# A change to a kernel

A Trainium2 kernel in Tile. Each change is traced through the code before it is run; then its result is given, and at the end why.

## The inputs

From the reference program:

~~~python
kernel_name = 'mk_adj_preln_d2_adj_512_3f3451'
def setup_inputs(seed: int = 0):
    np.random.seed(seed)
    _w = jnp.asarray
    def _rec_inputs():
        import jax
        import jax.numpy as jnp
        _gk = jax.random.key(seed)
        x = -0.0002928 + 1 * jax.random.normal(jax.random.fold_in(_gk, 1), (32, 512, 512), jnp.float32)
        _a = jax.random.bernoulli(jax.random.fold_in(_gk, 2), 0.0078125, (512, 512))
        _af = _a.astype(jnp.float32)
        adj = _af
        return x, adj
    x, adj = _rec_inputs()
    def _L0_gnn_setup():
        import jax, jax.numpy as jnp
        import numpy as np
        B, N, D, H = (4, 2048, 512, 8)
        HD = D // H
        key = jax.random.key(seed)
        ks = jax.random.split(key, 10)
        x = jax.random.normal(ks[0], (B, N, D), dtype=jnp.float32)
        adj = (jax.random.uniform(ks[1], (N, N)) < 0.1).astype(jnp.float32)
        s = 1.0 / np.sqrt(D)
        Wq = jax.random.normal(ks[2], (D, D), dtype=jnp.float32) * s
        Wk = jax.random.normal(ks[3], (D, D), dtype=jnp.float32) * s
        Wv = jax.random.normal(ks[4], (D, D), dtype=jnp.float32) * s
        Wo = jax.random.normal(ks[5], (D, D), dtype=jnp.float32) * s
        bq = jnp.zeros((D,), jnp.float32)
        bk = jnp.zeros((D,), jnp.float32)
        bv = jnp.zeros((D,), jnp.float32)
        bo = jnp.zeros((D,), jnp.float32)
        return {'x': x, 'adj': adj, 'Wq': Wq, 'bq': bq, 'Wk': Wk, 'bk': bk, 'Wv': Wv, 'bv': bv, 'Wo': Wo, 'bo': bo}
    _L0_gnn_all = _L0_gnn_setup()
    _L0_gnn_in = {k: v for k, v in _L0_gnn_all.items() if k in ('Wq', 'bq', 'Wk', 'bk', 'Wv', 'bv', 'Wo', 'bo', )}
    del _L0_gnn_all
    def _L1_gnn_setup():
        import jax, jax.numpy as jnp
        import numpy as np
        ALPHA = 0.2
        key = jax.random.key(seed)
        k0, k1, k2, k3 = jax.random.split(key, 4)
        B, N, C, F = (64, 1024, 512, 512)
        x = jax.random.normal(k0, (B, N, C), dtype=jnp.float32)
        W = jax.random.normal(k1, (C, F), dtype=jnp.float32) * (1.414 / np.sqrt(C + F))
        a = jax.random.normal(k2, (2 * F, 1), dtype=jnp.float32) * (1.414 / np.sqrt(2 * F + 1))
        beta = jnp.ones((1,), dtype=jnp.float32)
        mask = (jax.random.uniform(k3, (N, N)) < 0.3).astype(jnp.float32)
        return {'x': x, 'W': W, 'a': a, 'beta': beta, 'mask': mask}
    _L1_gnn_all = _L1_gnn_setup()
    _L1_gnn_in = {k: v for k, v in _L1_gnn_all.items() if k in ('W', 'a', 'beta', )}
    del _L1_gnn_all
    return {
        "x": x,
        "adj": adj,
        "L0_gnn_Wq": _L0_gnn_in["Wq"],
        "L0_gnn_bq": _L0_gnn_in["bq"],
        "L0_gnn_Wk": _L0_gnn_in["Wk"],
        "L0_gnn_bk": _L0_gnn_in["bk"],
        "L0_gnn_Wv": _L0_gnn_in["Wv"],
        "L0_gnn_bv": _L0_gnn_in["bv"],
        "L0_gnn_Wo": _L0_gnn_in["Wo"],
        "L0_gnn_bo": _L0_gnn_in["bo"],
        "L1_gnn_W": _L1_gnn_in["W"],
        "L1_gnn_a": _L1_gnn_in["a"],
        "L1_gnn_beta": _L1_gnn_in["beta"],
    }
~~~

## The kernel

This version passes the check below. Parts that the changes do not touch are left out, as marked.

~~~python
from contextlib import ExitStack
import concourse.bass as bass
import concourse.tile as tile
from concourse import mybir
from concourse.bass import ts
from concourse.masks import make_identity
from concourse._compat import with_exitstack
F32 = mybir.dt.float32
BF16 = mybir.dt.bfloat16
I32 = mybir.dt.int32
U8 = mybir.dt.uint8
AF = mybir.ActivationFunctionType
ALU = mybir.AluOpType
AX = mybir.AxisListType
BY_HAND = {
    mybir.EngineType.PE, mybir.EngineType.DVE, mybir.EngineType.Pool, mybir.EngineType.Activation,
}
P = 128
HD = 64
NEG = -1e9
EPS = 1e-5
ALPHA = 0.2
VS = 2.0 ** 60
RMAX = 2.0 ** 60
H = 256
A11, A12, NA22, S1, S2, S3, S4 = range(7)
GAP = (13.0, 26.0, 14.0, 24.0)
GAPS = {0: (14.0, 1.0, 4.0, 24.0), 1: (12.0, 12.0, 2.0, 14.0)}
LAST_GAPS = (3.0, 14.0, 12.0, 3.0)
def product(nc, out, lhsT, rhs, start=True, stop=True, onto=False):
    for s in range(0, out.shape[0], HD):
        nc.tensor.matmul(
            out[s : s + HD], lhsT[:, s : s + HD], rhs, start=start, stop=stop, skip_group_check=onto
        )
def bcast_rows(ap, n):
    return bass.AP(tensor=ap.tensor, offset=ap.offset, ap=[[0, P], [1, n]])
# ... lines 37 to 54 left out
):
    nc = tc.nc
    B, N, D = x.shape
    T = N // P
    C = D // P
    NP = D // P
    const = ctx.enter_context(tc.tile_pool(name="const", bufs=1))
    def ctile(shape, name, dt=F32):
        return const.tile(shape, dt, name=name, tag=name)
    wq, wk, wv, wo, w1 = (ctile([P, 7, 2, H], n) for n in ("wq", "wk", "wv", "wo", "w1"))
# ... lines 65 to 89 left out
    dram = ctx.enter_context(tc.tile_pool(name="dram", bufs=2, space=bass.MemoryType.DRAM))
    def as_row(dst, col, name, mix=False):
        d = dram.tile([N], F32, name=f"row_{name}", tag="row")
        if mix:
            nc.sync.dma_start(d.rearrange("(p t) -> p t", t=T), col)
        else:
            nc.sync.dma_start(d.rearrange("(t p) -> p t", p=P), col, allow_slow_non_contiguous=True)
        nc.sync.dma_start(dst, d.unsqueeze(0).to_broadcast([P, N]))
    def mixed(ap):
        return ap.rearrange("p (q t) -> p t q", t=T)
# ... lines 100 to 102 left out
    work = fast.enter_context(tc.tile_pool(name="work", bufs=2))
    psum = fast.enter_context(tc.tile_pool(name="psum", bufs=1, space=bass.MemoryType.PSUM))
    def wtile(shape, name, tag, bufs, dt=F32):
        return work.tile(shape, dt, name=name, tag=tag, bufs=bufs)
    clock = {"pe": 0.0, "dve": 0.0}
    at_ends = [True]
    spare, ends = [], []
    def run_spare(i):
        _, ready, cost, fn, _ = spare.pop(i)
        clock["dve"] = max(clock["dve"], ready) + cost
        fn()
    def pe(us):
        clock["pe"] += us
        till = clock["pe"] + (1.0 if at_ends[0] else 0.4)
        while True:
            due = [i for i, (_, t, _) in enumerate(ends) if t <= till]
            fits = [
                (by, i) for i, (_, t, cost, _, by) in enumerate(spare)
                if max(clock["dve"], t) + cost <= till
            ]
            if due:
                ends.pop(due[0])[2]()
            elif fits:
                run_spare(min(fits)[1])
            else:
                return
    def dve(us):
        clock["dve"] = max(clock["dve"], clock["pe"]) + us
    def later(key, wait, by, cost, fn):
        now = max(clock["dve"], clock["pe"])
        spare.append((key, now + wait, cost, fn, now + by))
    def then(key, fn, wait=0.0):
        ends.append((key, clock["dve"] + wait, fn))
    def need(key):
        waits = at_ends[0] and key not in ("e", "es") and any(e[0] == key for e in spare + ends)
        run_all(key)
        if waits:
            clock["pe"] = max(clock["pe"], clock["dve"])
    def run_all(key):
        while True:
            mine = [i for i, e in enumerate(ends) if e[0] == key]
            todo = [i for i, e in enumerate(spare) if e[0] == key]
            if mine:
                ends.pop(mine[0])[2]()
            elif todo:
                run_spare(todo[0])
            else:
                return
    adj_sb = []
    adj_b = wtile([P, T, N], "adj_b", "oP", 3, BF16)
    def load_adj():
        for t in range(T):
            r = wtile([P, N], f"adj_{t}", "at", 4)
            nc.sync.dma_start(r, adj[ts(t, P), :])
            adj_sb.append(r)
    def turn_adj(k):
        p = psum.tile([P, N], F32, name=f"pa_{k}", tag=("po", "pd", "s")[k % 3])
        for t in range(T):
            nc.tensor.transpose(p[:, ts(t, P)], adj_sb[t][:, ts(k, P)], ident)
        nc.scalar.copy(adj_b[:, k, :], p)
        pe(0.5)
    def edges():
        one = wtile([P, P], "one", "rd", 1, BF16)
        nc.vector.memset(one, 1.0)
        p = psum.tile([P, N], F32, name="pe8", tag="pd")
        for k in range(T):
            nc.tensor.matmul(p, one, adj_b[:, k, :], start=k == 0, stop=k == T - 1)
        nc.vector.tensor_scalar(edge8, p, 0.0, HD ** -0.5, op0=ALU.not_equal, op1=ALU.mult)
    def masks():
        def mask(k):
            nc.vector.scalar_tensor_tensor(
                maskT[:, k, :], edge8, HD ** 0.5, adj_b[:, k, :], op0=ALU.mult, op1=ALU.subtract
            )
        def keep(k):
            nc.vector.tensor_copy(mixed(adjT[:, k, :]), adj_b[:, k, :].rearrange("p (t q) -> p t q", t=T))
        def other(t):
            sq = wtile([P, N], f"sq_{t}", "y", 3)
            nc.vector.scalar_tensor_tensor(sq, adj_sb[t], -1.0, adj_sb[t], op0=ALU.add, op1=ALU.mult)
            nc.vector.tensor_reduce(
                bad[:, t : t + 1], sq, axis=AX.X, op=ALU.max, apply_absolute_value=True
            )
        for k in range(T):
            mask(k)
            dve(0.75)
            later("bad", 40.0, 200.0, 0.75, lambda k=k: keep(k))
        for t in range(T):
            later("bad", 60.0, 200.0, 1.35, lambda t=t: other(t))
    def load_blocks(w, ap, name, queue):
        a21 = wtile([P, 2, H], f"a21_{name}", "hn", 4)
        for dst, r, c in ((w[:, A11], 0, 0), (w[:, NA22], 1, 1), (a21, 0, 1), (w[:, A12], 1, 0)):
            queue.dma_start(dst, ap[ts(r, H), ts(c, H)].rearrange("(c p) f -> p c f", p=P))
        return a21
    def combine(eng, w, a21, scale=None):
        if scale is not None:
            for t in (w[:, A11], w[:, A12], w[:, NA22], a21):
                eng.tensor_scalar(t, t, scale, 1.0, op0=ALU.mult, op1=ALU.mult)
        combine_first(eng, w, a21)
        combine_rest(eng, w, a21)
    def combine_first(eng, w, a21):
        eng.tensor_tensor(w[:, S1], a21, w[:, NA22], op=ALU.add)
    def combine_rest(eng, w, a21):
        eng.tensor_tensor(w[:, S2], w[:, S1], w[:, A11], op=ALU.subtract)
        eng.tensor_tensor(w[:, S3], w[:, A11], a21, op=ALU.subtract)
        eng.tensor_tensor(w[:, S4], w[:, A12], w[:, S2], op=ALU.subtract)
        eng.tensor_scalar(w[:, NA22], w[:, NA22], -1.0, 1.0, op0=ALU.mult, op1=ALU.mult)
    def value_row(a21, bvr):
        p = psum.tile([P, D], F32, name="pc", tag="x")
        for c in range(C):
            for o, blocks in enumerate(((wo[:, A11], wo[:, A12]), (a21, wo[:, NA22]))):
                product(
                    nc, p[:, ts(o, H)], bvr[:, c, :], blocks[c // 2][:, c % 2, :],
                    start=c == 0 and o == 0, stop=c == C - 1 and o == 1,
                )
        nc.vector.tensor_add(c_row, c_row, p)
        combine(nc.gpsimd, wo, a21)
    def row_constants():
        wa2 = wtile([P, 2, C, 2], "wa2", "wa2", 1)
        wa = wtile([P, 2, C], "wa", "wa", 1)
        def dot(g, c, o, ar):
            blocks = ((w1[:, A11], w1[:, A12]), (aw, w1[:, NA22]))
            scr = wtile([P, H], f"scr_{g}_{c}_{o}", "y", 3)
            nc.vector.tensor_tensor_reduce(
                scr, blocks[o][c // 2][:, c % 2, :], ar[:, ts(o, H)], 1.0, 0.0,
                op0=ALU.mult, op1=ALU.add, accum_out=wa2[:, g, c, o : o + 1],
            )
            if c == C - 1 and o == 1:
                nc.vector.tensor_tensor(wa[:, g, :], wa2[:, g, :, 0], wa2[:, g, :, 1], op=ALU.add)
                as_row((wa1_r, wa2_r)[g], wa[:, g, :], f"wa{g}")
                if g == 1:
                    combine(nc.gpsimd, w1, aw)
        for g in range(2):
            ar = wtile([P, D], f"a_{g}", ("s1", "as")[g], 1)
            nc.sync.dma_start(ar, bass.AP(tensor=a.tensor, offset=a.offset + g * D, ap=[[0, P], [1, D]]))
            for c in range(C):
                for o in range(2):
                    later("wa", 40.0, 75.0, 0.5, lambda g=g, c=c, o=o, ar=ar: dot(g, c, o, ar))
    def stats(src, name, mv):
        st = wtile([P, 6], f"st_{name}", "st", 4)
        nc.vector.bn_stats(st, src)
        nc.vector.bn_aggr(mv, st)
    def root(rstd, mv):
        nc.vector.tensor_scalar_add(rstd, mv[:, :, 1], EPS)
        nc.gpsimd.tensor_tensor(rstd, rstd, mhalf[:, : rstd.shape[1]], op=ALU.pow)
    def load(b):
        xs = []
        for t in range(T):
            r = wtile([P, D], f"x_{b}_{t}", "x", 4)
            (nc.scalar if b == 0 and t % 2 else nc.sync).dma_start(r, x[b, ts(t, P), :])
            xs.append(r)
        return xs
    def norm0(b, xs, wait=30.0, more=10.0):
        mv = wtile([P, T, 2], f"mv0_{b}", "mv0", 2)
        rstd = wtile([P, T], f"rs0_{b}", "rs0", 2)
        def first(t):
            stats(xs[t], f"a{b}_{t}", mv[:, t, :])
            n = T if b else 2
            if (t + 1) % n == 0:
                root(rstd[:, t + 1 - n : t + 1], mv[:, t + 1 - n : t + 1, :])
                for u in range(t + 1 - n, t + 1):
                    later(("x", b), more, more + 5.0, 0.55, lambda u=u: second(u))
        def second(t):
            nc.vector.tensor_scalar(
                xs[t], xs[t], mv[:, t, 0:1], rstd[:, t : t + 1], op0=ALU.subtract, op1=ALU.mult
            )
        for t in range(T):
            later(("x", b), wait, wait + 20.0, 0.95, lambda t=t: first(t))
    def pair(b, name, p, tag, bufs):
        return wtile([P, 2, N], f"{name}_{b}_{p}", tag, bufs)
    def block(pairs, k):
        i, j = divmod(k, 2)
        return pairs[i][:, :, ts(j, H)]
    def combos(b, name, pairs):
        b11, b12, b21, b22 = (block(pairs, k) for k in range(4))
        t2, t3 = (wtile([P, 2, H], f"{name}{i}_{b}", "T", 5) for i in (2, 3))
        nc.gpsimd.tensor_tensor(t3, b22, b12, op=ALU.subtract)
        nc.gpsimd.tensor_tensor(b12, b12, b11, op=ALU.subtract)
        nc.gpsimd.tensor_tensor(t2, b22, b12, op=ALU.subtract)
        return {"b11": b11, "b21": b21, "b22": b22, "t1": b12, "t2": t2, "t3": t3}
    def first_combo(b, name, pair0, eng):
        t1 = wtile([P, 2, H], f"{name}1_{b}", "T", 5)
        eng.tensor_tensor(t1, pair0[:, :, H:], pair0[:, :, :H], op=ALU.subtract)
        return t1
    def other_combos(b, name, pairs, t1):
        b11, b12, b21, b22 = (block(pairs, k) for k in range(4))
        t2, t3 = (wtile([P, 2, H], f"{name}{i}_{b}", "T", 5) for i in (2, 3))
        nc.gpsimd.tensor_tensor(t2, b22, t1, op=ALU.subtract)
        nc.gpsimd.tensor_tensor(t3, b22, b12, op=ALU.subtract)
        return {"b11": b11, "b21": b21, "b22": b22, "t1": t1, "t2": t2, "t3": t3}
    def fourth(b, name, B):
        B["t4"] = wtile([P, 2, H], f"{name}4_{b}", "T", 5)
        nc.gpsimd.tensor_tensor(B["t4"], B["t2"], B["b21"], op=ALU.subtract)
    def turn(b, st):
        xs = st["x"]
        need(("x", b))
        h = [pair(b, "hT", i, "hP", 2) for i in range(2)]
        def turned(p, c):
            for t in range(T):
                nc.tensor.transpose(p[:, ts(t, P)], xs[t][:, ts(c, P)], ident)
        def second(c, tag):
            p = psum.tile([P, 1 if c == 2 else 2, N], F32, name=f"pn{c}_{b}", tag=tag)[:, 0, :]
            turned(p, c)
            nc.scalar.activation(h[1][:, c - 2, :], p, AF.Relu)
        def first():
            p = psum.tile([P, 2, N], F32, name=f"pn0_{b}", tag="s")
            for c in range(2):
                turned(p[:, c, :], c)
            nc.scalar.activation(h[0], p, AF.Relu)
        if b:
            second(2, "po")
        first()
        if not b:
            second(2, "po")
        second(3, "qz")
        pe(2.4)
        st["h"] = h
    def seven(name, w, B, tokens, one, two, scale=1.0, more=None):
        def times(p, a, bl, start, onto=False):
            for m in range(2):
                for c in range(2):
                    wb, hb = w[:, a, c, :], B[bl][:, c, :]
                    lhsT, rhs = (hb, wb) if tokens else (wb, hb)
                    product(
                        nc, p[:, ts(m, H)], lhsT[:, ts(m, P)], rhs,
                        start=start and m == 0 and c == 0, stop=m == 1 and c == 1, onto=onto,
                    )
            pe(1.73)
        def tile1(tag):
            return psum.tile([P, N], F32, name=f"{tag}_{name}", tag=tag)
        x_ = tile1("x")
        times(x_, A11, "b11", True)
        y_ = tile1("y")
        nc.scalar.copy(y_, x_)
        yield
        qz = psum.tile([P, 2, N], F32, name=f"qz_{name}", tag="qz")
        z_ = qz[:, 1, :]
        times(qz[:, 0, :], S1, "t1", True)
        q_ = wtile([P, N], f"q5_{name}", "q5", 1)
        nc.scalar.activation(q_, qz[:, 0, :], AF.Copy, scale=scale)
        if more:
            more(q_)
        yield
        times(y_, S2, "t2", False, onto=True)
        nc.scalar.copy(z_, y_)
        yield
        times(x_, A12, "b21", False, onto=True)
        one(0, 0, x_)
        yield
        times(z_, S3, "t3", False, onto=True)
        two(1, 1, z_, q_)
        yield
        times(y_, S4, "b22", False, onto=True)
        two(0, 1, y_, q_)
        yield
        times(z_, NA22, "t4", False, onto=True)
        one(1, 0, z_)
    def halves(p):
        return p[:, 0:H], p[:, H:]
    def proj_q(b, st):
        q = st["qT"] = [wtile([P, N], f"qT_{b}_{f}", "qT", 4) for f in range(C)]
        def one(i, k, p):
            for m, ph in enumerate(halves(p)):
                f = 2 * i + m
                nc.vector.scalar_tensor_tensor(
                    q[f][:, ts(k, H)], ph, bq_c[:, f : f + 1], edge8[:, ts(k, H)],
                    op0=ALU.add, op1=ALU.mult,
                )
                dve(0.4)
        def two(i, k, p, r):
            for m, (ph, rh) in enumerate(zip(halves(p), halves(r))):
                f = 2 * i + m
                qh = q[f][:, ts(k, H)]
                nc.vector.scalar_tensor_tensor(
                    qh, ph, bq_c[:, f : f + 1], rh, op0=ALU.add, op1=ALU.add
                )
                dve(0.4)
                nc.gpsimd.tensor_tensor(qh, qh, edge8[:, ts(k, H)], op=ALU.mult)
        return seven(f"q{b}", wq, st["hT"], False, one, two)
    def proj_k(b, st):
        kT = st["kT"] = [wtile([P, N], f"kT_{b}_{f}", "kT", 4) for f in range(C)]
        def one(i, k, p):
            for m, ph in enumerate(halves(p)):
                f = 2 * i + m
                nc.scalar.activation(
                    kT[f][:, ts(k, H)], ph, AF.Identity, bias=bk_c[:, f : f + 1]
                )
        def two(i, k, p, r):
            for m, (ph, rh) in enumerate(zip(halves(p), halves(r))):
                f = 2 * i + m
                nc.vector.scalar_tensor_tensor(
                    kT[f][:, ts(k, H)], ph, bk_c[:, f : f + 1], rh, op0=ALU.add, op1=ALU.add
                )
                dve(0.4)
        return seven(f"k{b}", wk, st["hT"], False, one, two)
    def quarter(p):
        return p.rearrange("p (t f) -> p t f", t=2)
    def proj_v(b, st):
        v = st["v"] = [pair(b, "v", i, "vP", 2) for i in range(2)]
        def one(i, k, p):
            nc.scalar.copy(v[k][:, :, ts(i, H)], quarter(p))
        def two(i, k, p, r):
            nc.vector.tensor_tensor(v[k][:, :, ts(i, H)], quarter(p), quarter(r), op=ALU.add)
            dve(0.75)
        return seven(f"v{b}", wv, st["hT"], True, one, two)
    held, finished = [], set()
    def release():
        while held:
            held.pop(0)()
    def gap(b, j):
        return (LAST_GAPS if b == B - 1 else GAPS.get(b, GAP))[j]
    def scores(b, j, k, st, tag):
        if tag == "xy":
            ps = [psum.tile([P, N], F32, name=f"ps{s}_{b}_{j}_{k}", tag=tag[s]) for s in range(2)]
        else:
            p = psum.tile([P, 2, N], F32, name=f"ps_{b}_{j}_{k}", tag=tag)
            ps = [p[:, s, :] for s in range(2)]
        for s in range(2):
            rows = slice(s * HD, (s + 1) * HD)
            nc.tensor.matmul(
                ps[s], st["kT"][j][rows, ts(k, P)], st["qT"][j][rows, :], start=True, stop=True
            )
        pe(0.87)
# ... lines 424 to 430 left out
        else:
# ... lines 432 to 434 left out
            dve(1.2)
        st["e"][j].append(e)
        early = (b, j) == (0, 1)
        def total(k, e):
            if k == 1:
                st["es"][j] = wtile([P, 2, N], f"es_{b}_{j}", "es", 1)
            one, es = (st["e"][j][0] if k == 1 else st["es"][j]), st["es"][j]
            (nc.gpsimd if early else nc.vector).tensor_tensor(es, one, e, op=ALU.add)
        def rest():
            nc.scalar.activation(e, e, AF.Exp)
            if k and early:
                total(k, e)
            elif k:
                held.append(lambda: later(
                    "es", 2.2 if k < T - 1 and b > 1 else 1.2, gap(b, j) - 6.0 + k, 1.9 if j == 2 and b > 1 else 1.2,
                    lambda: total(k, e)
                ))
                if b > 1 or ((b, j - 1) if j else (b - 1, NP - 1)) in finished or (b, j) == (0, 0):
                    release()
        if k < T - 1:
            rest()
        else:
            then("e", rest)
    def values(b, j, st):
        need("e")
        need("es")
        po = st["po"] = psum.tile([P, N], F32, name=f"po_{b}_{j}", tag="po")
        e, v = st["e"][j], st["v"]
        for k in range(T):
            for s in range(2):
                nc.tensor.matmul(
                    po[s * HD : (s + 1) * HD, :],
                    v[k // 2][:, k % 2, (2 * j + s) * HD : (2 * j + s + 1) * HD],
                    e[k][:, s, :], start=k == 0, stop=k == T - 1,
                )
        pe(3.5)
        if j % 2 == 0:
            st["o"].append(pair(b, "oT", j // 2, "oP", 3))
        nc.scalar.copy(st["o"][j // 2][:, j % 2, :], po)
    def finish(b, j, st):
        need("rd")
        if (b, j) == (B - 1, NP - 1):
            return finish_last(b, j, st)
        pd = psum.tile([P, N], F32, name=f"pd_{b}_{j}", tag="pd")[:, :H]
        for s in range(2):
            for k in range(2):
                r = (2 * s + k) * 32
                nc.tensor.matmul(
                    pd[r : r + 32, :], ones[:, :32], st["es"][j][:, s, ts(k, H)], start=True, stop=True
                )
        pe(0.55)
        o = st["o"][j // 2][:, j % 2, :]
        rd = wtile([P, N], f"rd_{b}_{j}", "rd", 1)
        rq = rd[:, :H]
        def divide():
            nc.vector.reciprocal(rq, pd)
            then("rd", spread)
        def spread():
            d = dram.tile([2, N], F32, name=f"rd_{b}_{j}", tag="rd")
            nc.scalar.activation(pd, rq, AF.Copy, accum_out=rsum[:, b, j : j + 1])
            nc.scalar.dma_start(d.rearrange("s (k q) -> (s k) q", k=2), rq[0:P:32, :])
            for s in range(2):
                nc.sync.dma_start(rd[s * HD : (s + 1) * HD, :], d[s : s + 1, :].to_broadcast([HD, N]))
            then("rd", lambda: nc.gpsimd.tensor_tensor(o, o, rd, op=ALU.mult), 6.0)
        finished.add((b, j))
        release()
        later("rd", 0.0, gap(b, (j + 1) % NP) - 4.0 if (b, j) != (0, NP - 1) else 0.0, 1.7, divide)
    def finish_last(b, j, st):
        pd = psum.tile([P, N], F32, name=f"pd_{b}_{j}", tag="pd")
        for s in range(2):
            nc.tensor.matmul(
                pd[s * HD : (s + 1) * HD, :], ones[:, :HD], st["es"][j][:, s, :], start=True, stop=True
            )
        pe(0.95)
        o = st["o"][j // 2][:, j % 2, :]
        def divide(k):
            nc.vector.reciprocal(pd[:, ts(k, H)], pd[:, ts(k, H)])
            if k:
                nc.vector.tensor_tensor(o, o, pd, op=ALU.mult)
        finished.add((b, j))
        st["largest"] = lambda: nc.scalar.activation(
            pd, pd, AF.Copy, accum_out=rsum[:, b, j : j + 1]
        )
        for k in range(2):
            later("rd", 0.0, 0.0, 1.7 + 0.7 * k, lambda k=k: divide(k))
    def residual(b, st, i, tag="x1", bufs=3):
        if tag == "x":
            rs = [wtile([P, 1, D], f"x1_{b}_{i}_{t}", tag, bufs) for t in range(2)]
        else:
            rs = [pair(b, "x1", i, tag, bufs)]
        n = 2 // len(rs)
        for u, r in enumerate(rs):
            nc.sync.dma_start(
                r, x[b, ts(i * len(rs) + u, n * P), :].rearrange("(t p) f -> p t f", p=P)
            )
            for t in range(n):
                nc.gpsimd.tensor_tensor(r[:, t, :], r[:, t, :], c_row, op=ALU.add)
        st["x1"].append(rs)
    def x1_of(st, t):
        rs = st["x1"][t // 2]
        return rs[t % 2][:, 0, :] if len(rs) > 1 else rs[0][:, t % 2, :]
    def out_proj(b, st):
        x1 = st["x1"]
        st["mv"] = wtile([P, T, 2], f"mv1_{b}", "mv1", 2)
        st["s12"] = wtile([P, 2, T], f"s12_{b}", "s12", 2)
        st["hn"] = [None] * T
        def parts(k, i, p):
            n = 2 // len(x1[k])
            for u, r in enumerate(x1[k]):
                yield r[:, :, ts(i, H)], quarter(p)[:, u * n : (u + 1) * n, :]
        def add(i, k, p):
            for r, p_ in parts(k, i, p):
                nc.vector.scalar_tensor_tensor(r, p_, 1.0 / VS, r, op0=ALU.mult, op1=ALU.add)
                dve(0.75 if len(x1[k]) == 1 else 0.45)
        def one(i, k, p):
            add(i, k, p)
            if i == 1:
                norm1(b, st, (0, 1))
        def two(i, k, p, r):
            add(i, k, p)
            if i == 0:
                norm1(b, st, (2, 3))
        def more(q_):
            def share(i):
                for r, q in parts(1, i, q_):
                    nc.gpsimd.tensor_tensor(r, r, q, op=ALU.add)
            share(1)
            st["share"] = lambda: share(0)
        return seven(f"w{b}", wo, st["oT"], True, one, two, 1.0 / VS, more)
    def norm1(b, st, rows):
        key = ("hn", b)
        mv = st["mv"][:, rows[0] : rows[-1] + 1, :]
        rstd = wtile([P, 2], f"rs1_{b}_{rows[0]}", "rs1", 2)
        def first(i):
            t = rows[i]
            stats(x1_of(st, t), f"b{b}_{t}", mv[:, i, :])
            if i:
                root(rstd, mv)
                later(key, 2.5, 6.0, 0.4, second)
        def second():
            nb = wtile([P, 2], f"nb_{b}_{rows[0]}", "nb", 2)
            nc.vector.scalar_tensor_tensor(nb, mv[:, :, 0], -1.0, rstd, op0=ALU.mult, op1=ALU.mult)
            def rest(i):
                t = rows[i]
                hn = wtile([P, D], f"hn_{b}_{t}", "hn" if b < B - 1 else "kT", 4)
                nc.scalar.activation(
                    hn, x1_of(st, t), AF.Relu,
                    bias=nb[:, i : i + 1], scale=rstd[:, i : i + 1],
                )
                st["hn"][t] = hn
                for g, r in ((0, wa1_r), (1, wa2_r)):
                    later(key, 1.2, 10.0, 0.8, lambda t=t, g=g, r=r: third(t, g, r))
            for i in range(2):
                then(key, lambda i=i: rest(i), 1.8 * i)
        def third(t, g, r):
            scr = wtile([P, D], f"scr_{b}_{t}_{g}", "y", 3)
            nc.vector.tensor_tensor_reduce(
                scr, st["hn"][t], r, 1.0, 0.0, op0=ALU.mult, op1=ALU.add,
                accum_out=st["s12"][:, g, t : t + 1],
            )
            st["dots"] += 1
            if st["dots"] == 2 * T:
                logits(b, st)
        for i in range(2):
            later(key, 0.0, 6.0, 0.95, lambda i=i: first(i))
    def logits(b, st):
        need("bad")
        s12 = st["s12"]
        row = wtile([P, N], f"s1_{b}", "s1", 1)
        as_row(row, s12[:, 0, :], f"s1_{b}", mix=True)
        def start(k):
            z = wtile([P, N], f"at_{b}_{k}", "at" if b < B - 1 else "qT", 4)
            nc.vector.scalar_tensor_tensor(
                z, row, s12[:, 1, k : k + 1], adjT[:, k, :], op0=ALU.add, op1=ALU.mult
            )
            nc.vector.scalar_tensor_tensor(z, z, ALPHA, z, op0=ALU.mult, op1=ALU.max)
            st["at"].append(z)
            def rest():
                nc.scalar.activation(z, z, AF.Exp)
                if k:
                    later(("at", b), 1.0, 8.0, 0.75, total)
            def total():
                if k == 1:
                    st["as"] = wtile([P, N], f"as_{b}", "as", 1)
                nc.vector.tensor_tensor(st["as"], st["at"][0] if k == 1 else st["as"], z, op=ALU.add)
            then(("at", b), rest)
        for k in range(T):
            later(("at", b), 4.5, 20.0, 1.5, lambda k=k: start(k))
    def diagonal(b, st):
        need(("hn", b))
        need(("at", b))
        pd = psum.tile([P, T, HD], F32, name=f"pe_{b}", tag="x")
        for t in range(T):
            product(nc, pd[:, t, :], mixed(st["as"])[:, t, :], ones[:, :HD], start=True, stop=True)
        pe(0.25)
        bd = wtile([P, T], f"bd_{b}", "bd", 2)
        nc.vector.tensor_scalar(bd, pd[:, :, 0], beta_b, 1.0, op0=ALU.mult, op1=ALU.mult)
        for k in range(T):
            d = mixed(st["at"][k])[:, k, :]
            nc.vector.scalar_tensor_tensor(d, ident, bd[:, k : k + 1], d, op0=ALU.mult, op1=ALU.add)
        rd = wtile([P, T], f"rd1_{b}", "rd1", 2)
        nc.vector.reciprocal(rd, pd[:, :, 0])
        st["rd1"] = rd
        dve(3.0)
        nc.vector.tensor_tensor(dmax[:, 0, :], dmax[:, 0, :], pd[:, :, 0], op=ALU.max)
        nc.vector.scalar_tensor_tensor(fin, st["mv"], 0.0, fin, op0=ALU.mult, op1=ALU.add)
        nc.vector.tensor_tensor(dmax[:, 1, :], dmax[:, 1, :], rd, op=ALU.max)
    def gather(b, c, st):
        p = psum.tile([P, N], F32, name=f"pg_{b}_{c}", tag="xy"[c % 2])
        for k in range(T):
            product(
                nc, p, st["hn"][k][:, ts(c, P)], st["at"][k], start=k == 0, stop=k == T - 1
            )
        pe(3.43)
        if c % 2 == 0:
            st["g"].append(pair(b, "gT", c // 2, "hP", 2))
        g = st["g"][c // 2][:, c % 2, :]
        nc.scalar.copy(g.rearrange("p (t q) -> p t q", t=T), mixed(p))
    def final(b, st):
        x1, r = st["x1"], st["rd1"]
        def elu(i, k, s):
            y = wtile([P, N], f"y_{b}_{i}_{k}", "y", 3)
            for t in range(2):
                nc.scalar.activation(
                    y[:, ts(t, H)], s[:, ts(t, H)], AF.Exp, scale=r[:, 2 * k + t : 2 * k + t + 1]
                )
            nc.vector.tensor_scalar(y, y, 1.0, -1.0, op0=ALU.min, op1=ALU.add)
            for t in range(2):
                nc.vector.scalar_tensor_tensor(
                    y[:, ts(t, H)], s[:, ts(t, H)], r[:, 2 * k + t : 2 * k + t + 1], y[:, ts(t, H)],
                    op0=ALU.mult, op1=ALU.max,
                )
            dve(2.0)
            n = 2 // len(x1[k])
            for u, x_ in enumerate(x1[k]):
                yu = quarter(y)[:, u * n : (u + 1) * n, :]
                (nc.vector if b == B - 2 else nc.gpsimd).tensor_tensor(
                    yu, yu, x_[:, :, ts(i, H)], op=ALU.add
                )
            nc.sync.dma_start(
                out[b, ts(k, H), ts(i, H)].rearrange("(t p) f -> p t f", p=P), quarter(y)
            )
        def one(i, k, p):
            elu(i, k, p)
        def two(i, k, p, q):
            s = p if i == 0 else wtile([P, N], f"yq_{b}_{i}_{k}", "y", 3)
            nc.vector.tensor_tensor(s, p, q, op=ALU.add)
            dve(0.75)
            elu(i, k, s)
        return seven(f"y{b}", w1, st["gB"], True, one, two)
    states = {}
    def new_state(b):
        states[b] = {
            "x": load(b), "e": [[] for _ in range(NP)], "es": {}, "o": [], "x1": [], "at": [], "g": [],
            "dots": 0,
        }
        norm0(b, states[b]["x"], *((70.0, 4.0) if b > 2 else (20.0, 4.0) if b > 1 else (6.0, 2.0)))
    def unit(b, j):
        s = states.get(b)
        done = (b, j - 1) if j else (b - 1, NP - 1)
        if done[0] in states:
            values(*done, states[done[0]])
        if s is not None and j < NP:
            for k, tag in enumerate(("s", "xy", "qz", "s")):
                scores(b, j, k, s, tag)
    def denominators(b, j):
        done = (b, j - 1) if j else (b - 1, NP - 1)
        if done[0] in states:
            finish(*done, states[done[0]])
    def step(b):
        cur, nxt = states.get(b), states.get(b + 1)
        prev, old = states.get(b - 1), states.get(b - 2)
        def run(pieces):
            for _ in pieces:
                pass
        def V():
            run(proj_v(b, cur))
        def G(cs=range(C)):
            for c in cs:
                gather(b - 2, c, old)
        def first_y(g):
            states[g]["pieces"] = final(g, states[g])
            next(states[g]["pieces"])
        def y_(g):
            first_y(g)
            more_y(g)
        def more_y(g):
            st = states[g]
            for _ in range(2):
                next(st["pieces"])
            B = st["gB"]
            B["t4"] = B["t2"]
            nc.gpsimd.tensor_tensor(B["t4"], B["t2"], B["b21"], op=ALU.subtract)
        def z_(g):
            run(states[g]["pieces"])
        def Y():
            y_(b - 2)
            z_(b - 2)
        def most_of_y():
            y_(b - 2)
            run_all(("at", b - 1))
            for _ in range(3):
                next(old["pieces"])
        def X():
            old["gB"] = combos(b - 2, "vT", old["g"])
        def G1():
            G((0, 1))
            t1 = first_combo(b - 2, "vT", old["g"][0], nc.gpsimd)
            G((2, 3))
            old["gB"] = other_combos(b - 2, "vT", old["g"], t1)
        def turned():
            turn(b + 1, nxt)
            if b + 2 < B:
                new_state(b + 2)
        def W():
            most_of_w()
            run(prev["pieces"])
        def most_of_w():
            need("wa")
            fourth(b - 1, "uT", prev["oT"])
            prev["pieces"] = out_proj(b - 1, prev)
            for k in range(6):
                next(prev["pieces"])
                if k == 1:
                    prev["share"]()
                elif k == 2 and b == B:
                    run_all(("at", b - 2))
        def H_():
            nxt["hT"] = combos(b + 1, "tT", nxt["h"])
        def K():
            fourth(b + 1, "tT", nxt["hT"])
            run(proj_k(b + 1, nxt))
        def U():
            need("rd")
            if b == B:
                prev["oT"] = other_combos(b - 1, "uT", prev["o"], prev["t1"])
            else:
                prev["oT"] = combos(b - 1, "uT", prev["o"])
        def M():
            pieces = out_proj(b - 1, prev)
            for _ in range(3):
                next(pieces)
            fourth(b - 1, "uT", prev["oT"])
            prev["share"]()
            run(pieces)
        def T1():
            cur["t1"] = first_combo(b, "uT", cur["o"][0], nc.gpsimd)
        parts = {
            "V": V, "D": lambda: diagonal(b - 2, old), "G": G, "Y": Y, "N": turned, "W": W,
            "y": lambda: y_(b - 3), "z": lambda: z_(b - 3), "X": X, "M": M, "g": G1,
            "K": K, "U": U, "H": H_, "r": lambda: residual(b - 1, prev, 0),
            "t": T1, "n": lambda: run_all(("hn", b - 1)), "J": judge,
            "R": lambda: residual(b - 1, prev, 1, *{B: ("e", 4), B - 1: ("x", 4)}.get(b, ())),
            "Q": lambda: run(proj_q(b + 1, nxt)),
            "p": lambda: first_y(b - 3), "q": lambda: more_y(b - 3), "v": lambda: prev["largest"](),
            "m": lambda: run_all(("hn", b - 2)),
            "i": most_of_w, "l": lambda: run(prev["pieces"]),
            "P": most_of_y, "E": lambda: diagonal(b - 1, prev), "S": lambda: z_(b - 2),
            "f": lambda: residual(b, cur, 0, "x", 4),
            "c": lambda: value_row(ao, bvr), "w": row_constants,
        }
        order = {
            0: "0.V1.NH2c.3wK.Q", 1: "0.VUrR1.W2.NH3K.Q", B - 1: "0.VDU1.rRGX2.W3.ft",
            B: "0p.qmURzviDlngPES", B + 1: "gJY",
        }.get(b, "0.VDU1.rgY2.RMNH3.KQ")
        unit_ = 0
        at_ends[0] = b < 2 or b >= B - 1
        for part in order:
            if part.isdigit():
                unit_ = int(part)
                unit(b, unit_)
            elif part == ".":
                denominators(b, unit_)
            else:
                parts[part]()
        states.pop(b - 3, None)
    def judge():
        ok = wtile([P, T, 6], "ok", "ok", 1)
# ... lines 813 to 816 left out
        nc.vector.tensor_scalar(ok[:, :, 4], bad, 0.0, 1.0, op0=ALU.is_equal, op1=ALU.mult)
        rm = wtile([P, NP], "rm", "rm", 1)
        nc.vector.tensor_reduce(rm, rsum.rearrange("p b j -> p j b"), axis=AX.X, op=ALU.max)
        nc.vector.tensor_scalar(ok[:, :, 5], rm, RMAX, 1.0, op0=ALU.is_le, op1=ALU.mult)
        okm = wtile([P, 1], "okm", "okm", 1)
        nc.vector.tensor_reduce(okm, ok, axis=AX.XY, op=ALU.min)
        p = psum.tile([1, 1], F32, name="pok", tag="s")
        nc.tensor.matmul(p, okm, ones[:, 0:1], start=True, stop=True)
        nc.vector.tensor_scalar(flag, p, P - 0.5, 1.0, op0=ALU.is_lt, op1=ALU.mult)
    with tc.manual_schedule(engines=BY_HAND):
# ... lines 827 to 832 left out
        y_ = psum.tile([P, N], F32, name="y_first", tag="y")
        qz = psum.tile([P, 2, N], F32, name="qz_first", tag="qz")
        for _ in range(4):
            for p in (y_, qz[:, 0, :], qz[:, 1, :]):
                for t in range(T):
                    product(nc, p[:, ts(t, P)], ones, ident, start=t == 0, stop=t == T - 1)
        need(("x", 0))
        combine_first(nc.vector, wk, ak)
        turn(0, states[0])
# ... lines 842 to 846 left out
        combine(nc.gpsimd, wq, aq)
        for i, _ in enumerate(proj_k(0, states[0])):
            if 0 < i < T + 1:
                turn_adj(i - 1)
        av = load_blocks(wv, Wv, "v", nc.sync)
        new_state(1)
        ao = load_blocks(wo, Wo, "o", nc.sync)
        aw = load_blocks(w1, W, "w1", nc.sync)
        edges()
        masks()
        combine(nc.gpsimd, wv, av, VS)
        for _ in proj_q(0, states[0]):
            pass
# ... lines 860 to 864 left out
    with tc.If(again > 0):
        general_path(
            tc, x, adj, out, beta_b, ident, mhalf,
            ((wq, Wq), (wk, Wk), (wv, Wv), (wo, Wo), (w1, W)), (bq_c, bk_c), (bv, bo, a),
        )
def general_path(tc, x, adj, out, beta_b, ident, mhalf, weights, cols, rows):
    nc = tc.nc
    B, N, D = x.shape
    T = N // P
    C = D // P
# ... lines 875 to 879 left out
    wq, wk, wv, wo, w1 = plain
    bq_c, bk_c = cols
    with ExitStack() as ctx:
        work = ctx.enter_context(tc.tile_pool(name="gwork", bufs=1))
        psum = ctx.enter_context(tc.tile_pool(name="gpsum", bufs=1, space=bass.MemoryType.PSUM))
        def wt(shape, name):
            return work.tile(shape, F32, name="g_" + name, tag="g_" + name)
        def pt(shape, name):
            return psum.tile(shape, F32, name="g_" + name, tag="g_p" + name[:2])
# ... lines 889 to 895 left out
        wa, wa2 = wt([P, 2, C], "wa"), wt([P, C, P], "wa2")
# ... lines 897 to 909 left out
        pr, prT, oT = wt([P, T, N], "pr"), wt([P, T, N], "prT"), wt([P, C, N], "oT")
        mv, rstd, st = wt([P, T, 2], "mv"), wt([P, T], "rstd"), wt([P, 6], "st")
        mx, den, s1 = wt([P, T], "mx"), wt([P, T], "den"), wt([P, T], "s1")
        def norm_relu_T():
            for t in range(T):
                nc.vector.bn_stats(st, xt[:, t, :])
                nc.vector.bn_aggr(mv[:, t, :], st)
            nc.vector.tensor_scalar_add(rstd, mv[:, :, 1], EPS)
            nc.gpsimd.tensor_tensor(rstd, rstd, mhalf, op=ALU.pow)
            for t in range(T):
                nc.vector.tensor_scalar(
                    xn[:, t, :], xt[:, t, :], mv[:, t, 0:1], rstd[:, t : t + 1],
                    op0=ALU.subtract, op1=ALU.mult,
                )
            turned(xn, hT, AF.Relu)
        def turned(src, dst, func):
            for k in range(T):
                p = pt([P, N], "tr")
                for t in range(T):
                    nc.tensor.transpose(p[:, ts(t, P)], src[:, t, ts(k, P)], ident)
                nc.scalar.activation(dst[:, k, :], p, func)
        def tok(lhs, w, t):
            p = pt([P, D], "mm")
            for c in range(C):
                nc.tensor.matmul(p, lhs[:, c, ts(t, P)], w[:, c, :], start=c == 0, stop=c == C - 1)
            return p
# ... lines 936 to 1018 left out
_INS = [
# ... lines 1020 to 1022 left out
_OUTS = [((32, 512, 512), "float32")]
def kernel(**inputs):
# ... lines 1025 to 1031 left out
    for name in _INS:
        a = _np.ascontiguousarray(inputs[name])
        arrays[f"in_{name}_dram"] = a
        args.append(nc.dram_tensor(f"in_{name}_dram", a.shape, _mybir.dt.from_np(a.dtype), kind="ExternalInput").ap())
    for i, (shape, dtype) in enumerate(_OUTS):
        dt = _mybir.dt.from_np(_np.dtype(dtype))
        args.append(nc.dram_tensor(f"out_{i}_dram", shape, dt, kind="ExternalOutput").ap())
# ... lines 1039 to 1044 left out
~~~

## The check

Each version is built for the chip and then run in the instruction-level simulator with its race detector on. The run must end, and the outputs must be finite and agree with the reference within bounds. A version can fail by a data race, a semaphore race, a deadlock, NaN or inf, wrong values, a read of memory that it has not written, or a refusal by the build. The simulator fills memory that was never written with NaN and refuses most reads of bytes that still belong to an earlier tile. Tile gives a tile its slot at its first write; tiles of one tag take their slots in the order in which the code first writes them, while other ready work may be reordered; a deadlock over slots is found when the kernel is built. The race detector takes semaphore waits and drains, with what follows from them, as order. Queue order serves between TensorE's matmuls and transposes, except in the row-tile case below; on another engine it does not order a compute instruction's write after an earlier compute instruction's read, whatever the distance. It also counts as data races, when nothing orders them, two engines on one PSUM bank and 32-partition quadrant, reads included; two matmuls from different row tiles of one tiling mode into one bank and quadrant; and two Pool instructions in which different Q7 cores both read or both write the same 16 partitions, the cores being counted from each operand's start partition. A wait on an engine's compute instruction covers its earlier compute instructions. Most reads of SBUF or PSUM bytes last written under another tensor's name are refused, padding included.

## Change 1, to the kernel above

~~~diff
--- before.py
+++ after.py
@@ -235,7 +235,7 @@
             nc.sync.dma_start(ar, bass.AP(tensor=a.tensor, offset=a.offset + g * D, ap=[[0, P], [1, D]]))
             for c in range(C):
                 for o in range(2):
-                    later("wa", 40.0, 75.0, 0.5, lambda g=g, c=c, o=o, ar=ar: dot(g, c, o, ar))
+                    later("wa", 40.0, 90.0, 1.2, lambda g=g, c=c, o=o, ar=ar: dot(g, c, o, ar))
     def stats(src, name, mv):
         st = wtile([P, 6], f"st_{name}", "st", 4)
         nc.vector.bn_stats(st, src)
@@ -315,7 +315,7 @@
         second(3, "qz")
         pe(2.4)
         st["h"] = h
-    def seven(name, w, B, tokens, one, two, scale=1.0, more=None):
+    def seven(name, w, B, tokens, one, two, scale=1.0, more=None, pair_="qz"):
         def times(p, a, bl, start, onto=False):
             for m in range(2):
                 for c in range(2):
@@ -333,7 +333,7 @@
         y_ = tile1("y")
         nc.scalar.copy(y_, x_)
         yield
-        qz = psum.tile([P, 2, N], F32, name=f"qz_{name}", tag="qz")
+        qz = psum.tile([P, 2, N], F32, name=f"qz_{name}", tag=pair_)
         z_ = qz[:, 1, :]
         times(qz[:, 0, :], S1, "t1", True)
         q_ = wtile([P, N], f"q5_{name}", "q5", 1)
@@ -446,7 +446,7 @@
                 total(k, e)
             elif k:
                 held.append(lambda: later(
-                    "es", 2.2 if k < T - 1 and b > 1 else 1.2, gap(b, j) - 6.0 + k, 1.9 if j == 2 and b > 1 else 1.2,
+                    "es", 2.2 if k < T - 1 and b > 1 else 1.2, gap(b, j) - 6.0 + k, 1.9 if j == 2 else 1.2,
                     lambda: total(k, e)
                 ))
                 if b > 1 or ((b, j - 1) if j else (b - 1, NP - 1)) in finished or (b, j) == (0, 0):
@@ -473,7 +473,7 @@
         nc.scalar.copy(st["o"][j // 2][:, j % 2, :], po)
     def finish(b, j, st):
         need("rd")
-        if (b, j) == (B - 1, NP - 1):
+        if b == B - 1 and j >= NP - 2:
             return finish_last(b, j, st)
         pd = psum.tile([P, N], F32, name=f"pd_{b}_{j}", tag="pd")[:, :H]
         for s in range(2):
@@ -500,7 +500,7 @@
         release()
         later("rd", 0.0, gap(b, (j + 1) % NP) - 4.0 if (b, j) != (0, NP - 1) else 0.0, 1.7, divide)
     def finish_last(b, j, st):
-        pd = psum.tile([P, N], F32, name=f"pd_{b}_{j}", tag="pd")
+        pd = psum.tile([P, N], F32, name=f"pd_{b}_{j}", tag=("pd", "po")[j % 2])
         for s in range(2):
             nc.tensor.matmul(
                 pd[s * HD : (s + 1) * HD, :], ones[:, :HD], st["es"][j][:, s, :], start=True, stop=True
@@ -512,9 +512,9 @@
             if k:
                 nc.vector.tensor_tensor(o, o, pd, op=ALU.mult)
         finished.add((b, j))
-        st["largest"] = lambda: nc.scalar.activation(
+        st["largest"].append(lambda: nc.scalar.activation(
             pd, pd, AF.Copy, accum_out=rsum[:, b, j : j + 1]
-        )
+        ))
         for k in range(2):
             later("rd", 0.0, 0.0, 1.7 + 0.7 * k, lambda k=k: divide(k))
     def residual(b, st, i, tag="x1", bufs=3):
@@ -560,7 +560,7 @@
                     nc.gpsimd.tensor_tensor(r, r, q, op=ALU.add)
             share(1)
             st["share"] = lambda: share(0)
-        return seven(f"w{b}", wo, st["oT"], True, one, two, 1.0 / VS, more)
+        return seven(f"w{b}", wo, st["oT"], True, one, two, 1.0 / VS, more, "s" if b == B - 1 else "qz")
     def norm1(b, st, rows):
         key = ("hn", b)
         mv = st["mv"][:, rows[0] : rows[-1] + 1, :]
@@ -572,6 +572,7 @@
                 root(rstd, mv)
                 later(key, 2.5, 6.0, 0.4, second)
         def second():
+            need("wa")
             nb = wtile([P, 2], f"nb_{b}_{rows[0]}", "nb", 2)
             nc.vector.scalar_tensor_tensor(nb, mv[:, :, 0], -1.0, rstd, op0=ALU.mult, op1=ALU.mult)
             def rest(i):
@@ -620,10 +621,10 @@
             then(("at", b), rest)
         for k in range(T):
             later(("at", b), 4.5, 20.0, 1.5, lambda k=k: start(k))
-    def diagonal(b, st):
+    def diagonal(b, st, tag="x"):
         need(("hn", b))
         need(("at", b))
-        pd = psum.tile([P, T, HD], F32, name=f"pe_{b}", tag="x")
+        pd = psum.tile([P, T, HD], F32, name=f"pe_{b}", tag=tag)
         for t in range(T):
             product(nc, pd[:, t, :], mixed(st["as"])[:, t, :], ones[:, :HD], start=True, stop=True)
         pe(0.25)
@@ -675,8 +676,16 @@
                 out[b, ts(k, H), ts(i, H)].rearrange("(t p) f -> p t f", p=P), quarter(y)
             )
         def one(i, k, p):
-            elu(i, k, p)
+            if b == B - 2 and i == 0:
+                st["elu"] = [lambda: elu(i, k, p)]
+            else:
+                elu(i, k, p)
         def two(i, k, p, q):
+            if b == B - 2:
+                st["elu"].append(lambda: add(i, k, p, q))
+            else:
+                add(i, k, p, q)
+        def add(i, k, p, q):
             s = p if i == 0 else wtile([P, N], f"yq_{b}_{i}_{k}", "y", 3)
             nc.vector.tensor_tensor(s, p, q, op=ALU.add)
             dve(0.75)
@@ -686,7 +695,7 @@
     def new_state(b):
         states[b] = {
             "x": load(b), "e": [[] for _ in range(NP)], "es": {}, "o": [], "x1": [], "at": [], "g": [],
-            "dots": 0,
+            "dots": 0, "largest": [],
         }
         norm0(b, states[b]["x"], *((70.0, 4.0) if b > 2 else (20.0, 4.0) if b > 1 else (6.0, 2.0)))
     def unit(b, j):
@@ -735,6 +744,16 @@
             run_all(("at", b - 1))
             for _ in range(3):
                 next(old["pieces"])
+        def rest_of_y():
+            block0, *others = old["elu"]
+            others[0]()
+            block0()
+            others[1]()
+            z_(b - 2)
+        def last_sums_behind():
+            while any(e[0] == ("hn", b - 2) for e in spare):
+                run_spare(next(i for i, e in enumerate(spare) if e[0] == ("hn", b - 2)))
+            run_all("rd")
         def X():
             old["gB"] = combos(b - 2, "vT", old["g"])
         def G1():
@@ -750,7 +769,6 @@
             most_of_w()
             run(prev["pieces"])
         def most_of_w():
-            need("wa")
             fourth(b - 1, "uT", prev["oT"])
             prev["pieces"] = out_proj(b - 1, prev)
             for k in range(6):
@@ -786,16 +804,16 @@
             "t": T1, "n": lambda: run_all(("hn", b - 1)), "J": judge,
             "R": lambda: residual(b - 1, prev, 1, *{B: ("e", 4), B - 1: ("x", 4)}.get(b, ())),
             "Q": lambda: run(proj_q(b + 1, nxt)),
-            "p": lambda: first_y(b - 3), "q": lambda: more_y(b - 3), "v": lambda: prev["largest"](),
-            "m": lambda: run_all(("hn", b - 2)),
+            "p": lambda: first_y(b - 3), "q": lambda: more_y(b - 3), "v": lambda: [f() for f in prev["largest"]],
+            "m": lambda: run_all(("hn", b - 2)), "k": last_sums_behind,
             "i": most_of_w, "l": lambda: run(prev["pieces"]),
-            "P": most_of_y, "E": lambda: diagonal(b - 1, prev), "S": lambda: z_(b - 2),
+            "P": most_of_y, "E": lambda: diagonal(b - 1, prev, "po"), "S": rest_of_y,
             "f": lambda: residual(b, cur, 0, "x", 4),
             "c": lambda: value_row(ao, bvr), "w": row_constants,
         }
         order = {
             0: "0.V1.NH2c.3wK.Q", 1: "0.VUrR1.W2.NH3K.Q", B - 1: "0.VDU1.rRGX2.W3.ft",
-            B: "0p.qmURzviDlngPES", B + 1: "gJY",
+            B: "k0pq.mURzviDlngPES", B + 1: "gJY",
         }.get(b, "0.VDU1.rgY2.RMNH3.KQ")
         unit_ = 0
         at_ends[0] = b < 2 or b >= B - 1
~~~

### Trace

1. The diff, hunk by hunk.
   - `row_constants`: the "wa" entries get `by` 90 and cost 1.2.
   - `seven`: new argument `pair_`, the PSUM tag of the [P,2,N] tile.
   - `scores`: the "es" cost is 1.9 for j == 2 in every batch.
   - `finish`: (31,2) joins (31,3) in `finish_last`. Its tag is "pd" for j=2 and "po" for j=3, and `largest` becomes a list.
   - `out_proj`: batch 31 uses tag "s".
   - `norm1.second`: takes over `need("wa")` from `most_of_w`.
   - `diagonal`: tag argument, "po" for batch 31.
   - `final`: batch 30 defers three blocks into `st["elu"]`; `rest_of_y` runs them.
   - `last_sums_behind` is part "k". Order 32 becomes `k0pq.mURzviDlngPES`.

2. PSUM space. The tags are x, y, po, pd (one bank each) and s, qz (two each), with bufs=1: 4 + 4 = 8 banks. No new tag appears, and "s" already holds [P,2,N]. The total is unchanged.

3. Do the changed "wa" numbers let a reader run before its data? `wa1_r` and `wa2_r` are read by `third`, which is queued only by `rest`, which is queued only by `second`. `second` now begins with `need("wa")`, so all 16 dots and both `as_row` calls are emitted first. `combine(nc.gpsimd, w1, aw)` runs inside the last dot. The first user of the combined w1 is `final(0)` in step 2, after `D`, whose `need(("hn", 0))` forces `second`. Every product of `final` that reads w1 sees the combined blocks.

4. Slots behind the later dots. `aw` sits in "hn" (4 slots), and hn_0_t takes a slot in `rest`, after `second`. a_0 holds "s1" and a_1 holds "as"; s1_0 and as_0 come in or after `logits(0)`, which needs all eight `third` calls. The dots' `scr` uses "y" and is touched by DVE only. No tile is first written ahead of an unemitted reader of its slot.

5. Does nesting `need` inside a running entry corrupt the lists? `run_spare` pops its entry before `fn()`. `pe` rebuilds `due` and `fits` on each turn, and `run_all` and `last_sums_behind` recompute indices. `second` can be emitted between two matmul groups, but its Pool work waits only on DVE dots emitted just before it. Those dots wait for loads and earlier "y" users, none of which is a later Pool instruction. No cycle forms.

6. "es" has one slot, so `total(1)` of the next head pair must follow the matmuls that read the present es. In batches 0 and 1 entries are held until `finish`, which emits the matmuls before `release()`. A higher cost by itself makes its own entry fit later. For (31,3), entries are released at once: k=1 is ready 2.2 later and costs 1.2, so 3.4. After k=2 and k=3 the horizon is 1.74 + 1.0 = 2.74. It does not fit before `finish(31,2)` emits its matmuls, since `need("rd")` calls no `pe`. Within a pair, k=1 has the smallest `by`, so es is created first.

7. `finish_last(31,2)` writes pd_31_2 in "pd" over partitions 0-63 and 64-127, 512 columns. The two `divide` entries share `by`; k=0 has lower cost and index, so it goes first. The product touches `o[1][:,0,:]`. `t` reads only `o[0]`. `other_combos` at `U` follows `need("rd")`, and "k" has already run those entries. DVE reads one PSUM input and one SBUF input, which is legal. rsum[:,31,2] used to be written by `spread`; now it is written at "v", where the list runs both lambdas. `judge`, in step 33, therefore has that column written.

8. Who takes "pd" before "v"? Nobody: pd_31_3 uses "po". In "po", po_31_3 is written by `values` at "0" and copied by ACT in the same call. pd_31_3 follows at ".", is divided by `U`, and is read by ACT at "v". pe_31 takes "po" at "E", after "v". Each tile's last reader is emitted before the next first write.

9. "k" before "0". The loop drains only spare entries of ("hn", 30). A `second` run there leaves `rest` in `ends`, which the test ignores, so the loop ends. "m" and `run_all` finish the rest. If it reaches `logits(30)`, s1_29, as_29 and at_29 were last used by start, diagonal and gather of batch 29, all emitted in step 31. `new_state` supplies `largest` for each batch.

10. "q" before ".". `more_y(29)` takes qz and q5 and issues the S2 product and t4. "z" finishes batch 29 before "i", so q5_w31 comes after q5_y29's last reader. `finish(31,3)` does not use these tags.

11. Tag "s" for qz_w31: the last earlier user is ps_31_3_3. Its read into e, on DVE, was emitted in `scores`. The next user is `pok` in step 33, after "l" has read z.

12. The deferral in `final(30)`. `most_of_y` passes three yields: one(0,0,x_), two(1,1,z_) and two(0,1,y_), so `elu` = [block0, (1,1), (0,1)]. Does the NA22 product overwrite z before (1,1) is read? No: `others[0]()` reads z and q_ first, then block0 reads x_, then (0,1) reads y_, and only then `z_` issues NA22. `one(1,0)` has i=1 and is not deferred. Lambdas bind per-call arguments, and `add` exists before any call.

13. What could take those tiles between "P" and "S"? Only "E" lies there: po, bd and rd1. rd1 has two slots, so rd1_31 does not displace rd1_30. q5, x, y and qz get no new tile. The "y" tiles follow a new order, yq_1_1, y_1_1, y_0_0, y_0_1, y_1_0, in three slots. Each is freed by its own elu readers or its store, emitted before the fourth needs a slot. x1_30 is still held.

14. Engine order at "E": PE runs the diagonal after S4, and its `as` comes from DVE work emitted before. DVE diagonal work precedes the deferred elu, and nothing in it waits on elu. PE and DVE or ACT on "po" are ordered by data dependence; the Trainium skill says Tile serializes any same-bank pair of two engines within a tensor.

15. Left-out lines of `judge`, `scores`, `kernel` and the general path are not examined; the printed changes do not alter the names they take.

16. Weighing. No place led to a failure. The riskiest new access is the delayed read of z and q_ by block (1,1), closed by `others[0]()` standing before `z_(b - 2)`. Next is the "po" reuse, closed by "v" preceding "E". Residual risk is in the build-time clock, which moves emissions in batches 0 and 1. The forecast is a pass.

Verdict before the run: it passes the check (chance of passing: 88 in 100).

### Result

The version passed the check.

## Why change 1 passed

A near version deadlocked:

~~~text
DeadlockException: Deadlock detected!
Tile pe_31_26383 (needed by I-26384, InstMatmult from kernel.py::32) is waiting for a slot of tag 'x' of pool 'psum' (bufs=1); all of that tag's slots are held by x_y30_26307.
If the tiles on a line above must be live at the same time, raise bufs= for their tag or give some of them another tag.
  line 1057, in kernel: with _tile.TileContext(nc) as tc:
~~~

From that version to this one:

~~~diff
--- before.py
+++ after.py
@@ -622,8 +622,8 @@
         for k in range(T):
             later(("at", b), 4.5, 20.0, 1.5, lambda k=k: start(k))
-    def diagonal(b, st):
+    def diagonal(b, st, tag="x"):
         need(("hn", b))
         need(("at", b))
-        pd = psum.tile([P, T, HD], F32, name=f"pe_{b}", tag="x")
+        pd = psum.tile([P, T, HD], F32, name=f"pe_{b}", tag=tag)
         for t in range(T):
             product(nc, pd[:, t, :], mixed(st["as"])[:, t, :], ones[:, :HD], start=True, stop=True)
@@ -808,5 +808,5 @@
             "m": lambda: run_all(("hn", b - 2)), "k": last_sums_behind,
             "i": most_of_w, "l": lambda: run(prev["pieces"]),
-            "P": most_of_y, "E": lambda: diagonal(b - 1, prev), "S": rest_of_y,
+            "P": most_of_y, "E": lambda: diagonal(b - 1, prev, "po"), "S": rest_of_y,
             "f": lambda: residual(b, cur, 0, "x", 4),
             "c": lambda: value_row(ao, bvr), "w": row_constants,
~~~

The change makes `final(30)` put block (0,0) off: at "P", `one` stores `lambda: elu(i, k, p)`, and only "S" (`rest_of_y`) runs it. The tile `x_`, the only slot of PSUM tag "x", therefore still has unemitted readers when "E" calls `diagonal(31)`.

In the near version `diagonal` took `tag="x"` there. The message says so: `pe_31` needs a slot of tag 'x' (bufs=1), held by `x_y30`. The freeing reads, the ACT exponentials and the DVE max of block (0,0), come later in the code. On DVE the max stands behind the diagonal's own reads of `pd`, which need `pe_31` written. That this hand-kept order closes the cycle is the likely reading; the message names only the tag and the holder.

The passing version sends batch 31's diagonal to "po". That tag's last tile is `pd_31_3`, whose final reader is the ACT copy in `largest`, run at "v". In `zviDlngPES`, "v" precedes "E", so the slot can be freed before `pe_31` is written. The default `tag="x"` stays for "D", where no deferred block is held. The rule comes from the message and from the stated slot order.

On a chip. No chip run of this version is shown, and a pass in the simulator leaves that open.

The trace in hindsight. The forecast was right. Step 13 decided it: it asked what could take the deferred tiles between "P" and "S", and found only "E", on "po". Step 8 closed "po" itself, with "v" before "E". Step 14 adds that no DVE diagonal work waits on the deferred elu, which holds only because of that tag. Step 12's order, (1,1), then (0,0), then (0,1), then NA22, recounts correctly from the yields. Step 6 is too broad where it says that in batches 0 and 1 entries are held until `finish`: those of (0,0) are released at once, and for (0,1) `rest` calls `total` directly on Pool (`early`), for k=1 and k=2 ahead of the matmuls of `finish(0,0)` in the code. The change does not touch either path.

The pass settles step 16's doubt about emissions moved by the build-time clock, for this build. Step 15 left unseen lines unexamined; step 11 mentions the partly unprinted body of `scores`. Step 16 ranked the delayed z read first; the near run shows that the deferred x tile was the place that broke.

To carry over. When a change defers the readers of a single-slot PSUM tile, list every tile of the same tag first written between the old and the new place of those readers. Check that its slot is freed by work already emitted.
